# Placement of the second image's statistics gathering within the last step of the first image

A Trainium2 kernel in raw Bass, reviewed for correctness before it was run.

## The reference

~~~python
import numpy as np
import jax
import jax.numpy as jnp
def _softmax(x, axis=-1):
    return jax.nn.softmax(x, axis=axis)
def _gelu(x):
    return jax.nn.gelu(x, approximate=True)
def _silu(x):
    return jax.nn.silu(x)
def _sigmoid(x):
    return jax.nn.sigmoid(x)
def _layernorm(x, axis=-1, eps=1e-05):
    m = jnp.mean(x, axis=axis, keepdims=True)
    v = jnp.var(x, axis=axis, keepdims=True)
    return (x - m) / jnp.sqrt(v + eps)
def _scatter_add(tgt, idx, src, axis=0):
    return tgt.at[idx].add(src)
def _segment_sum(src, seg, n):
    return jax.ops.segment_sum(src, seg, n)
kernel_name = 'mk_conv_preact_d1_conv_nhwc384_r2_3da043'
def setup_inputs(seed: int=0):
    np.random.seed(seed)
    _w = jnp.asarray
    def _rec_inputs():
        import jax
        import jax.numpy as jnp
        _gk = jax.random.key(seed)
        x = 0.0001064 + 1 * jax.random.normal(jax.random.fold_in(_gk, 1), (2, 128, 128, 192), jnp.float32)
        return x
    x = _rec_inputs()
    def _L0_conv_setup():
        import jax, jax.numpy as jnp
        import numpy as np
        WINDOW = (1, 5, 20)
        FILL = 1.0
        def box_sum(x, axis, w):
            if w == 1:
                return x
            lo = w // 2
            hi = w - lo - 1
            xm = jnp.moveaxis(x, axis, -1)
            shp = xm.shape
            xr = xm.reshape(-1, 1, shp[-1])
            k = jnp.ones((1, 1, w), x.dtype)
            y = jax.lax.conv_general_dilated(xr, k, window_strides=(1,), padding=[(lo, hi)])
            return jnp.moveaxis(y.reshape(shp), -1, axis)
        key = jax.random.key(seed)
        x = jax.random.normal(key, (2, 128, 128, 192), dtype=jnp.float32)
        return {'x': x}
    _L0_conv_all = _L0_conv_setup()
    _L0_conv_in = {k: v for k, v in _L0_conv_all.items() if k in ()}
    del _L0_conv_all
    return {'x': x}
def reference(x):
    import jax
    import jax.numpy as jnp
    def _L0_conv_ref(x):
        import jax, jax.numpy as jnp
        import numpy as np
        WINDOW = (1, 5, 20)
        FILL = 1.0
        def box_sum(x, axis, w):
            if w == 1:
                return x
            lo = w // 2
            hi = w - lo - 1
            xm = jnp.moveaxis(x, axis, -1)
            shp = xm.shape
            xr = xm.reshape(-1, 1, shp[-1])
            k = jnp.ones((1, 1, w), x.dtype)
            y = jax.lax.conv_general_dilated(xr, k, window_strides=(1,), padding=[(lo, hi)])
            return jnp.moveaxis(y.reshape(shp), -1, axis)
        w0, w1, w2 = WINDOW
        s = box_sum(box_sum(x, 1, w0), 2, w1)
        num = box_sum(s * s, 3, w2)
        d = box_sum(box_sum(box_sum(x * x, 1, w0), 2, w1), 3, w2)
        c0 = box_sum(jnp.ones((x.shape[1],), x.dtype), 0, w0)
        c1 = box_sum(jnp.ones((x.shape[2],), x.dtype), 0, w1)
        norm = c0[:, None] * c1[None, :]
        denum = d * norm[None, :, :, None]
        return jnp.nan_to_num(num / denum, nan=FILL)
    def _gn(v, G=32, eps=1e-05):
        B_, H_, W_, C_ = v.shape
        g = v.reshape(B_, H_, W_, G, C_ // G)
        m = jnp.mean(g, axis=(1, 2, 4), keepdims=True)
        s = jnp.var(g, axis=(1, 2, 4), keepdims=True)
        return ((g - m) / jnp.sqrt(s + eps)).reshape(v.shape)
    def _ln_c(v, eps=1e-06):
        m = jnp.mean(v, axis=-1, keepdims=True)
        s = jnp.var(v, axis=-1, keepdims=True)
        return (v - m) / jnp.sqrt(s + eps)
    def _ln_t(v, eps=1e-05):
        m = jnp.mean(v, axis=-1, keepdims=True)
        s = jnp.var(v, axis=-1, keepdims=True)
        return (v - m) / jnp.sqrt(s + eps)
    def _to_tokens(v):
        B_, H_, W_, C_ = v.shape
        return v.reshape(B_, H_ * W_, C_)
    def _from_tokens(t, like):
        return t.reshape(like.shape)
    x = x + _L0_conv_ref(_gn(x))
    return x
_drawn_inputs = setup_inputs
def setup_inputs(seed=0):
    import zlib
    import numpy as np
    out = dict(_drawn_inputs(seed))
    spreads = {}
    factors = {}
    for name, (base, spread) in spreads.items():
        noise = np.random.default_rng([zlib.crc32(name.encode()), seed]).standard_normal(out[name].shape)
        drawn = base * np.exp(spread * noise) if base else spread * noise
        out[name] = jnp.asarray(drawn.astype(out[name].dtype))
    for name, factor in factors.items():
        out[name] = (out[name] * factor).astype(out[name].dtype)
    return out
~~~

## The kernel before

This version passed the check below.

~~~python
from contextlib import ExitStack
import concourse.bass as bass
from concourse import mybir
F32 = mybir.dt.float32
ALU = mybir.AluOpType
ACT = mybir.ActivationFunctionType
AX = mybir.AxisListType
BATCH, ROWS, W, C = 2, 128, 128, 192
GROUPS = 32
GC = C // GROUPS
W_WIN, C_WIN = 5, 20
W_LO = W_WIN // 2
C_LO = C_WIN // 2
C_HI = C_WIN - C_LO - 1
EPS = 1e-5
TINY = 1e-26
CA = 128
CB = C - CA
NA = CA + C_LO
B0 = CA - C_HI - 1
NB = C - B0
PAIR = 2
STEP = 8
PPS = STEP // PAIR
STEPS = ROWS // STEP
TOTAL = BATCH * STEPS
PAIRS = STEPS * PPS
PCOLS = PAIR * C
TILES = PCOLS // 128
QUAD = 2
RING = 4
AHEAD = ((3,), (4,), (5,), (6,)), ((), (4,), (5,), (6, 7))
NONE = ((), (), (), ())
RAW = 10
SLOTS = RAW + STEPS
HOME = (RAW, 0)
LOADS = 8
LOAD_STEPS = STEPS // LOADS
SUMMED = PPS - 1
PADDED = C_LO + C + C_HI
SUM_STEPS = 2
KEEP_WARM = 32
BLOCK = 32
BLOCKS = ROWS // BLOCK
SPB = BLOCK // STEP
LATE_SETS = ((0, 3), (1, 2))
TRIPLES = (2 * BLOCKS, 2 * len(LATE_SETS))
COUNT = tuple(ROWS * GC // n for n in TRIPLES)
ACT_GROUPS = 8
DVE_GROUPS = GROUPS - ACT_GROUPS
ACT_COUNT = ROWS * GC
FROM = (7, 10)
REST = 12
LEFT = [(0, g) for g in range(PPS * (REST - FROM[0]), DVE_GROUPS)] \
    + [(1, g) for g in range(PPS * (REST - FROM[1]), DVE_GROUPS)]
MEASURED = REST + -(-len(LEFT) // (2 * PPS))
ACT_FROM = 10
ACT_SUMS = 4
ACT_STEPS = 2 * ACT_GROUPS // ACT_SUMS
POOL_FROM, POOL_TO = 10, 14
MEAN_AT, VAR_AT = (STEPS - 1, 1), (STEPS - 1, 3)
TK=(15,0)
def static(v):
    return isinstance(v, int)
def wait_count(eng, sem, count):
    if not static(count) or count > 0:
        eng.wait_ge(sem, count)
def window_ratio_kernel(nc, x, out):
    ctx = ExitStack()
    with ctx:
        sb = lambda name, shape: ctx.enter_context(nc.sbuf_tensor(name, shape, F32))
        ps = lambda name: ctx.enter_context(nc.psum_tensor(name, [128, 512], F32))
        sem = lambda name: ctx.enter_context(nc.semaphore(name))
        xs = sb("xs", [128, SLOTS * STEP, C])
        xc = sb("xc", [128, RING, PCOLS])
        xc2 = sb("xc2", [128, RING, PCOLS])
        s2 = [sb(f"s2_{i}", [128, PCOLS]) for i in range(2)]
        u = [sb(f"u_{i}", [128, PCOLS]) for i in range(2)]
        q = [sb(f"q_{i}", [128, PCOLS]) for i in range(2)]
        t1 = sb("t1", [128, PPS, PCOLS])
        t2 = sb("t2", [128, QUAD, PCOLS])
        b5 = sb("b5", [128, W])
        b5d = sb("b5d", [128, W])
        b20a = sb("b20a", [128, NA])
        b20b = sb("b20b", [128, PAIR, NB])
        b20a_r = [sb(f"b20a_r{b}", [128, NA]) for b in range(BATCH)]
        b20b_r = [sb(f"b20b_r{b}", [128, PAIR, NB]) for b in range(BATCH)]
        mean_c = [sb(f"mean_c{b}", [128, C]) for b in range(BATCH)]
        averager = [sb(f"averager{b}", [128, 128]) for b in range(BATCH)]
        c1_row = sb("c1_row", [128, W])
        c1_mean = sb("c1_mean", [128, PCOLS])
        tiny_bias = sb("tiny_bias", [128, 1])
        wins = sb("wins", [128, 2, PAIR, PADDED])
        padded = wins[:, 0, :, :]
        win_a = wins[:, 1, :, :]
        unused = wins[:, :, :, :].rearrange("p i r c -> p (i r c)")[:, 0:ACT_COUNT]\
            .rearrange("p (r c) -> p r c", c=GC)
        act_sums = sb("act_sums", [128, 2, ACT_GROUPS])
        act_m2 = sb("act_m2", [128, ACT_GROUPS])
        win_b = sb("win_b", [128, PAIR, PADDED])
        inv_var_g = sb("inv_var_g", [128, GROUPS])
        inv_var_c = sb("inv_var_c", [128, C])
        triples = [sb(f"triples{b}", [128, GROUPS, TRIPLES[b], 3]) for b in range(BATCH)]
        dev = sb("dev", [128, GROUPS, TRIPLES[0]])
        mean_sum = sb("mean_sum", [128, GROUPS])
        dev_sum = sb("dev_sum", [128, GROUPS])
        m2_sum = sb("m2_sum", [128, GROUPS])
        ssq_c = sb("ssq_c", [128, C])
        inv_var = sb("inv_var", [128, 2])
        S = [ps("S0"), ps("S1")]
        U = [ps("U0"), ps("U1")]
        D = [ps("D0"), ps("D1")]
        N = [ps("N0"), ps("N1")]
        mean_ps = D[1][:, PCOLS:PCOLS + GROUPS]
        var_ps = D[1][:, PCOLS + GROUPS:PCOLS + GROUPS + 2]
        var_g_ps = D[1][:, PCOLS + GROUPS + 2:PCOLS + 2 * GROUPS + 2]
        c1_mean_ps = N[1][:, 0:PCOLS]
        loaded0 = [sem(f"loaded0_{j}") for j in range(LOADS)]
        loaded1 = [sem(f"loaded1_{j}") for j in range(len(LATE_SETS))]
        raw_kept = sem("raw_kept")
        c1_mean_in_psum = sem("c1_mean_in_psum")
        c1_mean_ready = sem("c1_mean_ready")
        raw_centred = sem("raw_centred")
        consts_ready = sem("consts_ready")
        pool_own = sem("pool_own")
        dve_own = sem("dve_own")
        mean_sum_ready = sem("mean_sum_ready")
        mean_in_psum = sem("mean_in_psum")
        ssq_ready = sem("ssq_ready")
        var_in_psum = sem("var_in_psum")
        mean_ready = sem("mean_ready")
        b20_ready = sem("b20_ready")
        inv_var_c_ready = sem("inv_var_c_ready")
        scaled = sem("scaled")
        win2_ready = sem("win2_ready")
        win4_ready = sem("win4_ready")
        win_step = sem("win_step")
        summed_ready = sem("summed_ready")
        xc_ready = sem("xc_ready")
        xc2_ready = sem("xc2_ready")
        s_ready = sem("s_ready")
        u_ready = sem("u_ready")
        s2_ready = sem("s2_ready")
        us_ready = sem("us_ready")
        d_ready = sem("d_ready")
        n_ready = sem("n_ready")
        r0_ready = sem("r0_ready")
        q_ready = sem("q_ready")
        measured = sem("measured")
        act_measured = sem("act_measured")
        t1_ready = sem("t1_ready")
        t2_ready = sem("t2_ready")
        ratio_ready = sem("ratio_ready")
        out_ready = sem("out_ready")
        stored = [sem("stored0"), sem("stored1")]
        block = ctx.enter_context(nc.Block())
        def is_summed(t, k, b):
            return b == 1 and k == SUMMED and not (static(t) and t == TOTAL - 1)
        def u_count(t, k, b):
            if b == 0:
                return PPS * t + k + 1
            return PAIRS + (PPS - 1) * (t - STEPS) + k + 1 - (k == SUMMED and is_summed(t, k, b))
        def u_count_before(t, k, back, b):
            return u_count(t - (k < back), (k - back) % PPS, b)
        def x_rows(n, b, pairs=1):
            return xs[:, bass.ds((n - b * PAIRS) * PAIR + HOME[b] * STEP, pairs * PAIR), :]
        def dram_rows(t, b, n, pairs):
            return t[b, bass.ds((n - b * PAIRS) * PAIR, pairs * PAIR), :, :].rearrange("h w c -> w h c")
        def raw_box(n, pairs=1):
            flat = xs[:, 0:RAW * STEP, :].rearrange("p r c -> p (r c)")
            return flat[:, bass.ds(n * PCOLS, pairs * PCOLS)]
        def centre(eng, ops, n, k, b):
            wait_count(eng, s_ready, n - RING + 1)
            wait_count(eng, xc2_ready, n - RING + 1)
            for c0, c1 in ((0, CA), (CA, C)):
                to = xc[:, k % RING, PAIR * c0:PAIR * c1].rearrange("p (r c) -> p r c", r=PAIR)
                mean = mean_c[b][:, c0:c1].unsqueeze(1).to_broadcast([128, PAIR, c1 - c0])
                last = ops.tensor_tensor(to, x_rows(n, b)[:, :, c0:c1], mean, ALU.subtract)
            last.then_inc(xc_ready, 1)
        @block.sync
        def _(sp):
            for j in range(LOADS):
                sp.dma_start(x_rows(j * LOAD_STEPS * PPS, 0, LOAD_STEPS * PPS),
                             dram_rows(x, 0, j * LOAD_STEPS * PPS, LOAD_STEPS * PPS)).then_inc(loaded0[j], 16)
            def store(t, b, parity):
                sp.wait_ge(out_ready, (PPS // QUAD) * (t + 1))
                sp.dma_start(dram_rows(out, b, t * PPS, PPS), x_rows(PPS * t, b, PPS)).then_inc(stored[parity], 16)
            def load1(t):
                arrived = next(loaded1[j] for j, blocks in enumerate(LATE_SETS) if t // SPB in blocks)
                sp.dma_start(x_rows(PAIRS + PPS * t, 1, PPS), dram_rows(x, 1, PAIRS + PPS * t, PPS)).then_inc(arrived, 16)
            for t in range(STEPS):
                if t < RAW:
                    sp.wait_ge(s2_ready, PPS * (t + 1))
                    load1(t)
                if 0 < t <= STEPS - RAW:
                    sp.wait_ge(stored[(t - 1) % 2], 16 * ((t - 1) // 2 + 1))
                    load1(RAW + t - 1)
                store(t, 0, t % 2)
            with sp.Fori(STEPS // 2, STEPS - 1) as i:
                store(2 * i, 1, 0)
                store(2 * i + 1, 1, 1)
            store(TOTAL - 2, 1, 0)
            for k in range(PPS):
                n = PPS * (TOTAL - 1) + k
                sp.wait_ge(out_ready, (PPS // QUAD) * (TOTAL - 1) + k + 1)
                sp.dma_start(dram_rows(out, 1, n, 1), x_rows(n, 1)).then_inc(stored[1], 16)
            sp.wait_ge(stored[0], 16 * TOTAL // 2)
            sp.wait_ge(stored[1], 16 * (TOTAL // 2 - 1 + PPS))
        def wait_loaded1(eng, j):
            eng.wait_ge(loaded1[j], 16 * SPB * len(LATE_SETS[j]))
        @block.gpsimd
        def _(pool):
            own = [0]
            def band(ap, conditions):
                nc.gpsimd.memset(ap, 1.0).then_inc(pool_own, 1)
                own[0] += 1
                for base, channel, pattern in conditions:
                    pool.wait_ge(pool_own, own[0])
                    nc.gpsimd.affine_select(out=ap, in_=ap, compare_op=ALU.is_ge, fill=0.0, base=base,
                                            pattern=pattern, channel_multiplier=channel)\
                      .then_inc(pool_own, 1)
                    own[0] += 1
            band(b5[:, :], [(W_LO, -1, [[1, W]]), (W_LO, 1, [[-1, W]])])
            band(b20a[:, :], [(C_HI, -1, [[1, NA]]), (C_LO, 1, [[-1, NA]])])
            band(b20b[:, :, :], [
                (B0 - CA + C_HI, -1, [[CB, PAIR], [1, NB]]), (CA - B0 + C_LO, 1, [[-CB, PAIR], [-1, NB]]),
                (0, 1, [[-CB, PAIR], [0, NB]]), (CB - 1, -1, [[CB, PAIR], [0, NB]])])
            pool.wait_ge(pool_own, own[0])
            nc.gpsimd.memset(averager[1][:, :], 1.0 / (TRIPLES[1] * 128))
            nc.gpsimd.memset(averager[0][:, :], 1.0 / (TRIPLES[0] * 128)).then_inc(consts_ready, 1)
            def centre_raw(n):
                box = raw_box(n, QUAD).rearrange("p (n w) -> p n w", n=QUAD)
                nc.gpsimd.tensor_tensor(box, box, c1_mean[:, :].unsqueeze(1).to_broadcast([128, QUAD, PCOLS]),
                                        ALU.subtract).then_inc(raw_centred, 1)
            def sum_fours(t):
                i = t - STEPS + 1
                pool.wait_ge(xc2_ready, PPS * t + SUMMED + 1)
                pool.wait_ge(inv_var_c_ready, 1)
                for c0, c1 in ((0, CA), (CA, C)):
                    source = xc2[:, SUMMED, PAIR * c0:PAIR * c1].rearrange("p (r c) -> p r c", r=PAIR)
                    last = nc.gpsimd.tensor_tensor(
                        padded[:, :, C_LO + c0:C_LO + c1], source,
                        inv_var_c[:, c0:c1].unsqueeze(1).to_broadcast([128, PAIR, c1 - c0]), ALU.mult)
                last.then_inc(scaled, 1)
                pool.wait_ge(scaled, i)
                n = C + 18
                nc.gpsimd.tensor_tensor(win_a[:, :, 0:n], padded[:, :, 0:n], padded[:, :, 1:n + 1], ALU.add)\
                  .then_inc(win2_ready, 1)
                pool.wait_ge(win2_ready, i)
                n = C + 16
                nc.gpsimd.tensor_tensor(win_b[:, :, 0:n], win_a[:, :, 0:n], win_a[:, :, 2:n + 2], ALU.add)\
                  .then_inc(win4_ready, 1)
            def step(t, b, raw=False, squaring=False):
                for k in range(0, PPS, QUAD):
                    if raw:
                        centre_raw(PPS * t + k)
                    for m in range(k + QUAD, k + 2 * QUAD):
                        if b and m == PPS + 1:
                            sum_fours(t)
                        centre(pool, nc.gpsimd, PPS * t + m, m, b)
                        if squaring:
                            n = PPS * t + m
                            pool.wait_ge(xc_ready, n + 1)
                            pool.wait_ge(xc2_ready, n)
                            pool.wait_ge(u_ready, n - RING + 1)
                            part = m % RING
                            nc.gpsimd.tensor_tensor(xc2[:, part, :], xc[:, part, :], xc[:, part, :], ALU.mult)\
                              .then_inc(xc2_ready, 1)
            for j in range(LOADS):
                pool.wait_ge(loaded0[j], 16)
            pool.wait_ge(raw_kept, PPS * RAW)
            pool.wait_ge(mean_ready, 1)
            for n in range(QUAD):
                centre(pool, nc.gpsimd, n, n, 0)
            pool.wait_ge(c1_mean_ready, 1)
            step(0, 0, True)
            with pool.Fori(1, RAW) as t:
                step(t, 0, True)
            with pool.Fori(POOL_FROM, POOL_TO) as t:
                step(t, 0, squaring=True)
            with pool.Fori(POOL_TO, STEPS - 1) as t:
                step(t, 0)
            for n in (PAIRS - 2, PAIRS - 1):
                centre(pool, nc.gpsimd, n, n, 0)
            for j in range(len(LATE_SETS)):
                wait_loaded1(pool, j)
            pool.wait_ge(act_measured, 2 * ACT_GROUPS)
            nc.gpsimd.memset(padded[:, :, :], 0.0).then_inc(pool_own, 1)
            pool.wait_ge(pool_own, own[0] + 1)
            pool.wait_ge(mean_ready, 2)
            for n in (PAIRS, PAIRS + 1):
                centre(pool, nc.gpsimd, n, n, 1)
            with pool.Fori(STEPS, TOTAL - 1) as t:
                step(t, 1)
            for n in (2 * PAIRS - 2, 2 * PAIRS - 1):
                centre(pool, nc.gpsimd, n, n, 1)
        @block.scalar
        def _(act):
            def square_xc(t, buf):
                act.wait_ge(xc_ready, t + 1)
                wait_count(act, u_ready, PPS * (t - 1))
                nc.scalar.activation(xc2[buf][:, :, :], xc[buf][:, :, :], ACT.Square).then_inc(xc2_ready, 1)
            def square_s(t, k, raw):
                n = PPS * t + k
                if raw:
                    act.wait_ge(raw_centred, (PPS // QUAD) * t + k // QUAD + 1)
                    source = raw_box(n)
                else:
                    act.wait_ge(s_ready, n + 1)
                    source = S[k % 2][:, 0:PCOLS]
                wait_count(act, n_ready, n - 1)
                nc.scalar.activation(s2[k % 2][:, :], source, ACT.Square).then_inc(s2_ready, 1)
            def keep_u(t, k, b):
                n = PPS * t + k
                act.wait_ge(u_ready, u_count(t, k, b))
                wait_count(act, d_ready, n - 1)
                nc.scalar.activation(u[k % 2][:, :], U[k % 2][:, 0:PCOLS], ACT.Copy).then_inc(us_ready, 1)
            def take_root(n, k):
                act.wait_ge(d_ready, n + 1)
                wait_count(act, t2_ready, n - 1)
                nc.scalar.activation(q[k % 2][:, :], D[k % 2][:, 0:PCOLS], ACT.Abs_reciprocal_sqrt,
                                     bias=tiny_bias[:, 0:1]).then_inc(r0_ready, 1)
            def square_root(n, k):
                act.wait_ge(r0_ready, n + 1)
                nc.scalar.activation(q[k % 2][:, :], q[k % 2][:, :], ACT.Square).then_inc(q_ready, 1)
            def square_xc(t, k, b):
                n = PPS * t + k
                if static(t) and (t, k) == (POOL_TO, 2):
                    act.wait_ge(xc2_ready, n)
                act.wait_ge(xc_ready, n + 1)
                if b and k == SUMMED:
                    act.wait_ge(d_ready, n - RING + 1)
                else:
                    wait_count(act, u_ready, u_count(t - 1, k, b))
                nc.scalar.activation(xc2[:, k % RING, :], xc[:, k % RING, :], ACT.Square).then_inc(xc2_ready, 1)
            def measure(kind, i):
                first = HOME[1] * STEP
                g = DVE_GROUPS + i
                nc.scalar.activation(unused, xs[:, first:first + ROWS, bass.ds(g * GC, GC)],
                                     (ACT.Identity, ACT.Square)[kind], scale=-1.0, bias=xs[:, first, bass.ds(g * GC, 1)],
                                     accum_out=act_sums[:, kind, bass.ds(i, 1)])\
                  .then_inc(act_measured, 1)
            def step(t, b, raw=False, to_raw=False, last=False, ahead=None, measuring=None):
                def measure_of_step(j):
                    i = ACT_SUMS * (t - ACT_FROM) + j
                    if False:
                        act.wait_ge(act_measured, i)
                    measure(measuring, i - measuring * ACT_GROUPS)
                b_next = 1 if static(t) and t == STEPS - 1 else b
                for k in range(PPS):
                    n = PPS * t + k
                    end = k == PPS - 1
                    if not (last and end):
                        square_s(t + end, (k + 1) % PPS, to_raw if end else raw)
                        if not is_summed(t, k + 1, b):
                            keep_u(t + end, (k + 1) % PPS, b_next if end else b)
                    take_root(n, k)
                    for m in (ahead or AHEAD[b])[k]:
                        square_xc(t + m // PPS, m % PPS, b_next if m >= PPS else b)
                    square_root(n, k)
                    if measuring is not None:
                        measure_of_step(k)
            act.wait_ge(consts_ready, 2)
            nc.scalar.activation(q[0][:, 0:1], tiny_bias[:, 0:1], ACT.Abs_reciprocal_sqrt)
            for n in range(PPS * RAW):
                act.wait_ge(s_ready, n + 1)
                nc.scalar.activation(raw_box(n), S[n % 2][:, 0:PCOLS], ACT.Copy).then_inc(raw_kept, 1)
            square_xc(0, 0, 0)
            act.wait_ge(c1_mean_in_psum, 1)
            nc.scalar.activation(c1_mean[:, :], c1_mean_ps, ACT.Copy).then_inc(c1_mean_ready, 1)
            square_xc(0, 1, 0)
            keep_u(0, 0, 0)
            square_s(0, 0, True)
            step(0, 0, True, True, ahead=((2, 3), (4,), (5,), (6,)))
            with act.Fori(1, RAW - 1) as t:
                step(t, 0, True, True)
            step(RAW - 1, 0, True, False, ahead=((3,), (4,), (5,), ()))
            for j in range(len(LATE_SETS)):
                wait_loaded1(act, j)
            with act.Fori(ACT_FROM, ACT_FROM + ACT_STEPS // 2) as t:
                step(t, 0, ahead=NONE, measuring=0)
            with act.Fori(ACT_FROM + ACT_STEPS // 2, POOL_TO - 1) as t:
                step(t, 0, ahead=NONE, measuring=1)
            step(POOL_TO - 1, 0, ahead=((), (), (), (6,)), measuring=1)
            step(STEPS - 2, 0)
            step(STEPS - 1, 0, ahead=((3,),(),(4,),(5,6)))
            step(STEPS, 1, ahead=((3,), (4,), (5,), (6, 7)))
            with act.Fori(STEPS + 1, TOTAL - 1) as t:
                step(t, 1)
            step(TOTAL - 1, 1, last=True, ahead=NONE)
        @block.tensor
        def _(pe):
            def box5(bank, data, k, weights):
                for j in range(TILES):
                    tile = data[:, k % RING, 128 * j:128 * (j + 1)]
                    mm = nc.tensor.matmul(bank[k % 2][:, 128 * j:128 * (j + 1)], tile, weights[:, :],
                                          start=True, stop=True)
                return mm
            def box5_raw(n):
                for r in range(PAIR):
                    row, half = (HOME[0] * STEP) + PAIR * n + r, slice(CB * r, CB * (r + 1))
                    nc.tensor.matmul(S[n % 2][:, 128 * r:128 * (r + 1)], xs[:, row, 0:CA], b5[:, :],
                                     start=True, stop=True)
                    mm = nc.tensor.matmul(S[n % 2][half, 128 * PAIR:PCOLS], xs[:, row, CA:C], b5[:, :],
                                          start=True, stop=True)
                return mm
            def first_stage(t, k, b, raw=False):
                n = PPS * t + k
                if not raw:
                    pe.wait_ge(xc_ready, n + 1)
                    wait_count(pe, s2_ready, n - 1)
                    box5(S, xc, k, b5).then_inc(s_ready, 1)
                if is_summed(t, k, b):
                    return
                pe.wait_ge(xc2_ready, n + 1)
                wait_count(pe, us_ready, u_count_before(t, k, 2, b))
                box5(U, xc2, k, b5d).then_inc(u_ready, 1)
            def box20(bank, data, b):
                o = bank[:, 0:PCOLS].rearrange("p (r c) -> p r c", r=PAIR)
                nc.tensor.matmul(o[:, 0, 0:NA], data[:, 0:128], b20a_r[b][:, :], start=True, stop=False,
                                 skip_group_check=True)
                nc.tensor.matmul(o[:, 1, 0:NA], data[:, 128:256], b20a_r[b][:, :], start=False, stop=False,
                                 skip_group_check=True)
                return nc.tensor.matmul(o[:, :, B0:C], data[:, 256:384], b20b_r[b][:, :, :], start=False, stop=True,
                                        skip_group_check=True)
            def second_stage(t, k, b, extra=None):
                n = PPS * t + k
                wait_count(pe, t1_ready, n - 1)
                if is_summed(t, k, b):
                    pe.wait_ge(summed_ready, t - STEPS + 1)
                    mm = nc.tensor.matmul(D[k % 2][:, 0:PCOLS], b5d[:, :], xc2[:, k, :], start=True, stop=True)
                else:
                    pe.wait_ge(us_ready, u_count(t, k, b))
                    mm = box20(D[k % 2], u[k % 2], b)
                if extra is not None:
                    mm = extra()
                mm.then_inc(d_ready, 1)
                pe.wait_ge(s2_ready, n + 1)
                wait_count(pe, t2_ready, n - 1)
                box20(N[k % 2], s2[k % 2], b).then_inc(n_ready, 1)
            def average_means(b):
                pe.wait_ge(mean_sum_ready, b + 1)
                return nc.tensor.matmul(mean_ps, averager[b][:, :], mean_sum[:, :], start=True, stop=True)
            def average_squares(b):
                pe.wait_ge(ssq_ready, b + 1)
                if b:
                    nc.tensor.matmul(var_g_ps, averager[0][:, :], ssq_c[:, 0:C:GC], start=True, stop=True)
                column = averager[0][:, 0:1]
                nc.tensor.matmul(var_ps[:, 0:1], ssq_c[:, 0:CA], column, start=True, stop=True)
                for r in range(PAIR):
                    mm = nc.tensor.matmul(var_ps[CB * r:CB * (r + 1), 1:2], ssq_c[:, CA:C], column,
                                          start=True, stop=True)
                return mm
            def spread_c1_mean():
                for r in range(PAIR):
                    cols, half = slice(128 * r, 128 * (r + 1)), slice(CB * r, CB * (r + 1))
                    nc.tensor.matmul(c1_mean_ps[:, cols], mean_c[0][0:1, 0:CA], c1_row[0:1, :],
                                     start=True, stop=True)
                    mm = nc.tensor.matmul(c1_mean_ps[half, 128 * PAIR:PCOLS], mean_c[0][0:1, CA:C], c1_row[0:1, :],
                                          start=True, stop=True)
                return mm
            def step(t, b, raw=False, to_raw=False, last=False, begun=False, extras=None):
                b_next = 1 if static(t) and t == STEPS - 1 else b
                for k in range(PPS):
                    end = k == PPS - 1
                    if not (last and end or begun and k == 0):
                        first_stage(t + end, (k + 1) % PPS, b_next if end else b, to_raw if end else raw)
                    second_stage(t, k, b, extras.get((t, k)) if extras else None)
            pe.wait_ge(consts_ready, 2)
            for n in range(PPS * RAW):
                if n % (PPS * LOAD_STEPS) == 0:
                    pe.wait_ge(loaded0[n // (PPS * LOAD_STEPS)], 16)
                wait_count(pe, raw_kept, n - 1)
                box5_raw(n).then_inc(s_ready, 1)
            for _ in range(KEEP_WARM):
                nc.tensor.matmul(N[0][:, 0:W], b5[:, :], b5[:, :], start=True, stop=True)
            average_means(0).then_inc(mean_in_psum, 1)
            pe.wait_ge(mean_ready, 1)
            spread_c1_mean().then_inc(c1_mean_in_psum, 1)
            first_stage(0, 0, 0, True)
            average_squares(0).then_inc(var_in_psum, 1)
            first_stage(0, 1, 0, True)
            pe.wait_ge(c1_mean_ready, 1)
            pe.wait_ge(b20_ready, 1)
            step(0, 0, True, True, begun=True)
            with pe.Fori(1, RAW - 1) as t:
                step(t, 0, True, True)
            pe.wait_ge(raw_kept, PPS * RAW)
            step(RAW - 1, 0, True, False)
            with pe.Fori(RAW, MEAN_AT[0]) as t:
                step(t, 0)
            for t in range(MEAN_AT[0], STEPS):
                step(t, 0, extras={MEAN_AT: lambda: average_means(1), VAR_AT: lambda: average_squares(1)})
            pe.wait_ge(b20_ready, 2)
            with pe.Fori(STEPS, TOTAL - 1) as t:
                step(t, 1)
            step(TOTAL - 1, 1, last=True)
        @block.vector
        def _(dve):
            own = [0]
            def link(ins):
                own[0] += 1
                ins.then_inc(dve_own, 1)
                dve.wait_ge(dve_own, own[0])
            def measure(b, j, g0, count):
                for g in range(count):
                    home = HOME[b] * STEP
                    rows = xs[:, home:home + ROWS, bass.ds((g0 + g) * GC, GC)]\
                        .rearrange("p (a r) c -> p a r c", r=BLOCK)
                    if b:
                        first, second = LATE_SETS[j]
                        rows = rows[:, first:second + 1:second - first, :, :]
                    else:
                        rows = rows[:, j, :, :]
                    to = triples[b][:, bass.ds(g0 + g, 1), 2 * j:2 * j + 2, :]
                    last = nc.vector.bn_stats(to.rearrange("p g a b -> p (g a b)"), rows)
                return last
            def sum_triples(b):
                nc.vector.tensor_reduce(mean_sum[:, :], triples[b][:, :, :, 1], AX.X, ALU.add)\
                  .then_inc(mean_sum_ready, 1)
                nc.vector.tensor_reduce(m2_sum[:, :], triples[b][:, :, :, 2], AX.X, ALU.add)
            def spread_mean(b):
                mean_g = mean_ps.unsqueeze(2)
                nc.vector.tensor_copy(mean_c[b][:, :].rearrange("p (g c) -> p g c", g=GROUPS),
                                      mean_g.to_broadcast([128, GROUPS, GC])).then_inc(mean_ready, 1)
                link(nc.vector.tensor_tensor(dev[:, :, 0:TRIPLES[b]], triples[b][:, :, :, 1],
                                             mean_g.to_broadcast([128, GROUPS, TRIPLES[b]]), ALU.subtract))
            def sum_squares(b):
                d = dev[:, :, 0:TRIPLES[b]]
                by_channel = lambda a: a[:, :].unsqueeze(2).to_broadcast([128, GROUPS, GC])
                link(nc.vector.tensor_tensor(d, d, d, ALU.mult))
                link(nc.vector.tensor_reduce(dev_sum[:, :], d, AX.X, ALU.add))
                nc.vector.scalar_tensor_tensor(ssq_c[:, :].rearrange("p (g c) -> p g c", g=GROUPS),
                                               by_channel(dev_sum), float(COUNT[b]), by_channel(m2_sum),
                                               ALU.mult, ALU.add).then_inc(ssq_ready, 1)
            def fold_variance(b):
                link(nc.vector.tensor_scalar(inv_var[:, :], var_ps, 1.0 / COUNT[0], EPS, ALU.mult, ALU.add))
                link(nc.vector.reciprocal(inv_var[:, :], inv_var[:, :]))
                nc.vector.tensor_scalar(b20a_r[b][:, :], b20a[:, :], inv_var[:, 0:1], None, ALU.mult)
                nc.vector.tensor_scalar(b20b_r[b][:, :, :], b20b[:, :, :], inv_var[:, 1:2], None, ALU.mult)\
                  .then_inc(b20_ready, 1)
            def spread_inverse():
                link(nc.vector.tensor_scalar(inv_var_g[:, :], var_g_ps, 1.0 / COUNT[0], EPS, ALU.mult, ALU.add))
                link(nc.vector.reciprocal(inv_var_g[:, :], inv_var_g[:, :]))
                nc.vector.tensor_copy(inv_var_c[:, :].rearrange("p (g c) -> p g c", g=GROUPS),
                                      inv_var_g[:, :].unsqueeze(2).to_broadcast([128, GROUPS, GC]))\
                  .then_inc(inv_var_c_ready, 1)
            def sum_windows(t):
                done = SUM_STEPS * (t - STEPS)
                boxed = xc2[:, SUMMED, :].rearrange("p (r c) -> p r c", r=PAIR)
                dve.wait_ge(win4_ready, t - STEPS + 1)
                for i, (to, source, shift, n) in enumerate(((win_a, win_b, 4, C + 8), (boxed, win_a, 8, C))):
                    nc.vector.tensor_tensor(to[:, :, 0:n], source[:, :, 0:n], source[:, :, shift:shift + n],
                                            ALU.add).then_inc(win_step, 1)
                    dve.wait_ge(win_step, done + i + 1)
                nc.vector.tensor_tensor(boxed, boxed, win_b[:, :, 16:16 + C], ALU.add).then_inc(summed_ready, 1)
            def quotient(n, k):
                dve.wait_ge(q_ready, n + 1)
                nc.vector.scalar_tensor_tensor(t1[:, k, :], D[k % 2][:, 0:PCOLS], -TINY, q[k % 2][:, :],
                                               ALU.add, ALU.mult).then_inc(t1_ready, 1)
                dve.wait_ge(n_ready, n + 1)
                nc.vector.scalar_tensor_tensor(t2[:, k % QUAD, :], N[k % 2][:, 0:PCOLS], TINY, q[k % 2][:, :],
                                               ALU.add, ALU.mult).then_inc(t2_ready, 1)
            def finish(n, k, b, pairs, count):
                flat = lambda a: a.rearrange("p a b -> p (a b)")
                ratio = flat(t1[:, k:k + pairs, :])
                rows = flat(x_rows(n, b, pairs))
                dve.wait_ge(t2_ready, n + pairs)
                nc.vector.scalar_tensor_tensor(ratio, ratio, 2.0, flat(t2[:, k % QUAD:k % QUAD + pairs, :]),
                                               ALU.add, ALU.mult).then_inc(ratio_ready, 1)
                dve.wait_ge(ratio_ready, count)
                nc.vector.scalar_tensor_tensor(rows, ratio, 1.0, rows, ALU.min, ALU.add).then_inc(out_ready, 1)
            def step(t, b, before=None, after=None, last=False):
                for k in range(PPS):
                    n = PPS * t + k
                    if before and (t, k) in before:
                        before[t, k]()
                    if k == 1 and is_summed(t, SUMMED, b):
                        sum_windows(t)
                    quotient(n, k)
                    if after:
                        after(k)
                    if last:
                        finish(n, k, b, 1, (PPS // QUAD) * t + k + 1)
                    elif k % QUAD == QUAD - 1:
                        finish(n + 1 - QUAD, k + 1 - QUAD, b, QUAD, (PPS // QUAD) * t + k // QUAD + 1)
            nc.vector.memset(tiny_bias[:, :], -TINY)
            link(nc.vector.memset(c1_row[:, :], float(W_WIN)))
            for e in range(W_LO):
                for w in (e, W - 1 - e):
                    last = nc.vector.memset(c1_row[:, w:w + 1], float(W_LO + 1 + e))
            link(last)
            dve.wait_ge(consts_ready, 1)
            nc.vector.scalar_tensor_tensor(b5d[:, :], b5[:, :], -1.0, c1_row[:, :], ALU.mult, ALU.mult)\
              .then_inc(consts_ready, 1)
            for j in range(BLOCKS):
                for load in range(j * LOADS // BLOCKS, (j + 1) * LOADS // BLOCKS):
                    dve.wait_ge(loaded0[load], 16)
                last = measure(0, j, 0, GROUPS)
            link(last)
            sum_triples(0)
            dve.wait_ge(mean_in_psum, 1)
            spread_mean(0)
            sum_squares(0)
            dve.wait_ge(var_in_psum, 1)
            fold_variance(0)
            def measure1(j, g):
                measure(1, j, g, 1).then_inc(measured, 1)
            def take_act_sums():
                dve.wait_ge(act_measured, 2 * ACT_GROUPS)
                to = triples[1][:, DVE_GROUPS:GROUPS, :, :]
                by_triple = lambda a: a.unsqueeze(2).to_broadcast([128, ACT_GROUPS, TRIPLES[1]])
                total, squares = act_sums[:, 0, :], act_sums[:, 1, :]
                shift = xs[:, HOME[1] * STEP, DVE_GROUPS * GC:C:GC]
                link(nc.vector.tensor_tensor(act_m2[:, :], total, total, ALU.mult))
                nc.vector.scalar_tensor_tensor(to[:, :, :, 1], by_triple(total), -1.0 / ACT_COUNT, by_triple(shift),
                                               ALU.mult, ALU.add)
                link(nc.vector.scalar_tensor_tensor(act_m2[:, :], act_m2[:, :], -1.0 / ACT_COUNT, squares,
                                                    ALU.mult, ALU.add))
                link(nc.vector.tensor_scalar(to[:, :, :, 2], by_triple(act_m2[:, :]), 1.0 / TRIPLES[1], None,
                                             ALU.mult))
            with dve.Fori(0, FROM[0]) as t:
                step(t, 0)
            wait_loaded1(dve, 0)
            with dve.Fori(FROM[0], FROM[1]) as t:
                step(t, 0, after=lambda k: measure1(0, PPS * (t - FROM[0]) + k))
            wait_loaded1(dve, 1)
            with dve.Fori(FROM[1], REST) as t:
                step(t, 0, after=lambda k: (measure1(0, PPS * (t - FROM[0]) + k),
                                            measure1(1, PPS * (t - FROM[1]) + k)))
            def take_mean():
                dve.wait_ge(r0_ready, PPS * MEAN_AT[0] + MEAN_AT[1] + 1)
                spread_mean(1)
            def take_variance():
                dve.wait_ge(r0_ready, PPS * VAR_AT[0] + VAR_AT[1] + 1)
                fold_variance(1)
                spread_inverse()
            def take_sums():
                take_act_sums()
                dve.wait_ge(measured, len(LATE_SETS) * DVE_GROUPS)
                sum_triples(1)
            for t in range(REST, STEPS):
                pairs = [LEFT[2 * p:2 * p + 2] for p in range(PPS * (t - REST), PPS * (t - REST + 1))]
                step(t, 0, before={TK: take_sums, MEAN_AT: take_mean,
                                   VAR_AT: take_variance},
                     after=lambda k: sum_squares(1) if (t, k) == MEAN_AT else
                     [measure1(j, g) for j, g in pairs[k]])
            with dve.Fori(STEPS, TOTAL - 1) as t:
                step(t, 1)
            step(TOTAL - 1, 1, last=True)
def kernel(x):
    import numpy as np
    import concourse.bacc as bacc
    from concourse.bass_utils import run_bass_kernel_spmd
    nc = bacc.Bacc("TRN2", target_bir_lowering=False, num_devices=1)
    x = np.ascontiguousarray(x)
    x_dram = nc.dram_tensor("x", x.shape, F32, kind="ExternalInput").ap()
    out_dram = nc.dram_tensor("out", x.shape, F32, kind="ExternalOutput").ap()
    window_ratio_kernel(nc, x_dram, out_dram)
    r = run_bass_kernel_spmd(nc, [{"x": x}], core_ids=[0])
    return r.results[0]["out"]
~~~

## The change

The kernel computes a windowed similarity ratio on group-normalised input for two images. While the first image is processed, the second image's group statistics are measured in the background. The change moves the collection of those statistics (`take_sums`) one pair later in step 15, from pair 0 to pair 1. The vector engine would then start pair 0's quotient work sooner and gather the partial sums just before the mean is spread.

~~~diff
--- before.py
+++ after.py
@@ -58,9 +58,9 @@
 ACT_SUMS = 4
 ACT_STEPS = 2 * ACT_GROUPS // ACT_SUMS
 POOL_FROM, POOL_TO = 10, 14
 MEAN_AT, VAR_AT = (STEPS - 1, 1), (STEPS - 1, 3)
-TK=(15,0)
+TK=(15,1)
 def static(v):
     return isinstance(v, int)
 def wait_count(eng, sem, count):
     if not static(count) or count > 0:
~~~

## The check

The check is the build for the chip, then a run in the instruction-level simulator with its race detector on. The run must end, and the outputs must be finite and agree with the reference within bounds. The ways it can end:

A. it passes
B. a data race: two accesses to the same memory (SBUF, PSUM or DRAM) that nothing orders, a PSUM bank conflict among them
C. a semaphore race: a wait that different increments can meet, or an increment or clear that is not ordered with a wait and can change what the wait sees
D. deadlock or hang: instructions wait on each other for ever, whether the build finds the cycle, the simulator stops, or the run times out
E. NaN or inf turns up in an output or on the way
F. wrong values: finite, but they differ from the reference by more than the check allows
G. a read of memory that was never written or still holds another tile's data, or an access out of bounds
H. the build refuses the kernel: no space, an operand or instruction that the hardware rules do not allow, or a check of the builder such as low-precision accumulation
I. the chip stops the program with an error

## The review, before the run

**Least trusted place: the vector engine's hook table.** The constants give `STEPS = 128 // 8 = 16`, so `MEAN_AT = (STEPS - 1, 1)` is `(15, 1)` and `VAR_AT` is `(15, 3)`. The change sets `TK=(15,1)`. The hooks are passed as a dict literal, `before={TK: take_sums, MEAN_AT: take_mean, VAR_AT: take_variance}`.

Two of its keys are now equal, and Python keeps the later value. The table becomes `{(15,1): take_mean, (15,3): take_variance}`. `take_sums` has no other caller, so neither `take_act_sums` nor `sum_triples(1)` is emitted.

**mean_sum_ready.** The only increment is in `sum_triples`. Image 0 calls it directly, for count 1. Image 1 called it only through `take_sums`, so the count stays at 1. On the tensor engine, `average_means(1)` runs `pe.wait_ge(mean_sum_ready, b + 1)`, which needs 2. It can never be met.

**Who stops behind it**, with n = 4·15 + 1 = 61:
- PE: `second_stage(15, 1)` issues `box20` into D[1], then blocks inside `extra()`. `mm.then_inc(d_ready, 1)` sits on the matmul after that wait, so `d_ready` stays at 61.
- ACT: `take_root(61)` waits for `d_ready` ≥ 62. `r0_ready` stays at 61.
- DVE: `take_mean` waits for `r0_ready` ≥ 4·15 + 1 + 1 = 62. The quotient for pair 61 is never reached.
- Pool: it finishes image 0, since its last `centre` waits need `s_ready` 59 and 60. It clears `padded`, then stops at `pool.wait_ge(mean_ready, 2)`. That increment is in `spread_mean(1)`, behind DVE's stop.
- SP: `store(15, 0, ...)` needs `out_ready` ≥ 32. Only 30 have been posted.

All five engines are blocked, and no queued instruction can raise `mean_sum_ready`. The skill page "Debugging Trainium Hangs" lists an unsatisfiable semaphore wait as a kernel-level cause of hangs.

**Would the order have worked with distinct hooks?** Yes, if `take_sums` ran before `take_mean` on DVE. `sum_triples(1)` would then post its increment ahead of the `r0_ready` wait. The intended schedule is sound; the shared key is what loses it.

**Could another failure come first?**
- Lost waits: `take_sums` also held DVE's waits on `act_measured` and `measured`. Before the stop, DVE touches nothing of image 1 that those waits guarded. Its image-1 writes into `xs` come after `STEPS`.
- `wins`: ACT's scratch `unused` shares it with Pool's `padded` memset. Pool keeps its own `act_measured` wait of 2·8 = 16, and ACT posts 4 steps × 4 = 16. Safe.
- Unwritten reads: `triples[1][:, DVE_GROUPS:GROUPS]` and the image-1 sums would be unwritten or stale. Their readers on DVE, `spread_mean(1)` and `sum_squares(1)`, lie behind the blocked `take_mean`, and PE's `average_means(1)`, which reads `mean_sum`, is held by its own wait.
- Measurement hooks: `LEFT` has 4 + 16 = 20 entries, consumed in steps 12 to 14. Step 15's slices are empty and index nothing out of range.
- PSUM: `mean_ps` shares D[1] with pair 61's result. The matmul that would write it never issues, and ACT's read is still gated by `d_ready`.
- SBUF, shapes, dtypes and legality: allocations are untouched, and no new instruction form appears. The build has no reason to refuse the kernel for space or operands.
- Numerics: output for image 0 stops after pair 59, so no final comparison is reached.

Steps 0 to 14 and pair 0 of step 15 otherwise keep the order of the version that passed.

Chances: A 1%, B 1%, C 0.5%, D 96%, E 0.3%, F 0.4%, G 0.5%, H 0.2%, I 0.1%.

Forecast: D.

## The result

The version deadlocked.

~~~text
DeadlockException: Deadlock detected!
simulate(): machine quiescent with 11 timeline(s) still parked — deadlock:
  core 0 I-123: parked on SemWait { wait: SyncWait { sync_type: semaphore, id: 144, ant_name: Some("out_ready"), wait_mode: sem_ge_imm, wait_value: Some(32), wait_reg: None }, receive_overhead_ns: 0 }
  core 0 I-1286: parked on SemWait { wait: SyncWait { sync_type: semaphore, id: 135, ant_name: Some("d_ready"), wait_mode: sem_ge_imm, wait_value: Some(62), wait_reg: None }, receive_overhead_ns: 4 }
  core 0 I-2133: parked on DeviceAcquire { device: Engine { engine: PE, component: WAIT_STAGE }, role: OTHER, parts: DeviceParts { mask: 65535, mode: 0 } }
  core 0 I-2133: parked on SemWait { wait: SyncWait { sync_type: semaphore, id: 117, ant_name: Some("mean_sum_ready"), wait_mode: sem_ge_imm, wait_value: Some(2), wait_reg: None }, receive_overhead_ns: 29 }
  core 0 I-2135: parked on DeviceAcquire { device: Engine { engine: PE, component: WAIT_STAGE }, role: OTHER, parts: DeviceParts { mask: 65535, mode: 0 } }
  core 0 I-3042: parked on SemWait { wait: SyncWait { sync_type: semaphore, id: 137, ant_name: Some("r0_ready"), wait_mode: sem_ge_imm, wait_value: Some(62), wait_reg: None }, receive_overhead_ns: 7 }
  core 0 I-3043: parked on DeviceAcquire { device: Engine { engine: DVE, component: WAIT_STAGE }, role: OTHER, parts: DeviceParts { mask: 65535, mode: 0 } }
  core 0 I-3045: parked on DeviceAcquire { device: Engine { engine: DVE, component: WAIT_STAGE }, role: OTHER, parts: DeviceParts { mask: 65535, mode: 0 } }
  core 0 I-518: parked on SemWait { wait: SyncWait { sync_type: semaphore, id: 121, ant_name: Some("mean_ready"), wait_mode: sem_ge_imm, wait_value: Some(2), wait_reg: None }, receive_overhead_ns: 8 }
  The program has branches, so an instruction said to be still to come may never run.
  Core 0: PE is stuck at I-2133 (Matmult, kernel.py:443): mean_sum_ready (Sem117) is 1 and must be >= 2. Everything found on this core that adds to it has run; DVE I-2522 (TensorReduce, kernel.py:519) is the last in program order.
  Core 0: ACT is stuck at I-1286 (EventSemaphore, just before kernel.py:321): d_ready (Sem135) is 61 and must be >= 62. PE I-2133 (Matmult, kernel.py:443) would add 1, but PE is stuck at it; 10 more instructions would add to it.
  Core 0: PL is stuck at I-518 (EventSemaphore, just before kernel.py:178): mean_ready (Sem121) is 1 and must be >= 2. DVE I-3042 (TensorCopy, kernel.py:524) would add 1, but DVE is stuck at it.
[cut]
~~~

## Why

The edit changes one constant, `TK=(15,0)` to `TK=(15,1)`. With `STEPS` = 128 // 8 = 16, `MEAN_AT` is `(STEPS - 1, 1)`, which is also `(15, 1)`. The vector engine's hooks are the dict literal `before={TK: take_sums, MEAN_AT: take_mean, VAR_AT: take_variance}`. Two of its keys are now equal, so Python silently keeps the later value. What remains is `take_mean` at `(15, 1)` and `take_variance` at `(15, 3)`. `take_sums` has no other caller, so `take_act_sums` and `sum_triples(1)` are never emitted.

`mean_sum_ready` is raised only in `sum_triples`. Image 0 calls it directly, so the count reaches 1. The call for image 1 is gone, so no second increment exists in the program. The tool agrees: the semaphore "is 1 and must be >= 2", and "Everything found on this core that adds to it has run", with a TensorReduce on DVE as the last in program order.

The waits follow from code order in step 15, where pair 61 is 4·15 + 1.

- PE, in `second_stage`, issues `box20` for pair 61 and then calls `extra()`, which is `average_means(1)`. Its matmul waits for `mean_sum_ready` >= 2. The `d_ready` increment of pair 61 sits on that same matmul, because `mm = extra()` replaces `mm`. So `d_ready` stays at 61.
- ACT, in `take_root`, waits for `d_ready` >= 62 before it raises `r0_ready` for pair 61.
- DVE, in `take_mean`, waits for `r0_ready` >= 62 before `spread_mean(1)`. That TensorCopy carries the second `mean_ready` increment.
- Pool waits for `mean_ready` >= 2 after finishing image 0's centring.
- The wait for `out_ready` >= 32 matches `store(15, 0, ...)`, since (4 // 2)·16 = 32. The missing increments belong to DVE work behind `take_mean`.

The other four waits lead back to PE, and PE waits for an instruction that does not exist. This is a missing producer, not a ring of engines each holding what the next one needs.

No repair is shown. The smallest one the evidence supports is to restore `TK=(15,0)`. That text is the version that passed; the repair as a separate edit is not run. It cures the cause: the keys differ again, `take_sums` is emitted, and its increment precedes the `r0_ready` wait in DVE order.

To keep the later place, one hook at `(15, 1)` would have to call `take_sums()` and then `take_mean()` (not run). By the code, DVE would then post `mean_sum_ready` before it waits for `r0_ready`. Its own waits could be met: `act_measured` reaches 4·4 = 16, and `measured` reaches 20 + 8 + 20 = 48.

A distinct key later than `MEAN_AT`, such as `(15, 2)`, should not help (not run). DVE would wait for `r0_ready` first, and the increment PE needs would lie behind that wait.

Lowering PE's threshold to 1 would remove this stop and leave the loss in place (not run). By the code, PE would then average the first image's sums, because `mean_sum` would never be rewritten, and `spread_mean(1)` would read the part of `triples[1]` that `take_act_sums` never wrote. The pool engine, the PSUM layout and the loads have nothing to do with the fault.

The dict collision is read from the code; the tool shows only its consequence. The report is cut, so it does not settle what else was printed. No run shows whether the merged hook would pass or save time.

## On a chip

Yes, by the code the chip would hang too: PE waits for a count of 2 that no emitted instruction produces, and the other engines wait behind it. The skill page "Debugging Trainium Hangs" names an unsatisfiable semaphore wait as a cause of kernel hangs, which end in an execution timeout; no chip run is shown.

## The review in hindsight

The review was right in letter and cause. The deciding step was evaluating both keys as numbers and then reading the table as Python builds it: "Two of its keys are now equal, and Python keeps the later value." From there it counted the one remaining increment of `mean_sum_ready` against PE's need for 2.

Its chain matches the report value for value: `d_ready` stuck at 61 with 62 wanted, `r0_ready` wanted at 62, `mean_ready` wanted at 2, `out_ready` wanted at 32. It noticed that `extra()` replaces the matmul that carries `d_ready`, which is why ACT stops as well. It also separated the intended schedule, which by its reading works if `take_sums` runs before `take_mean` (not run), from the lost call. No real flaw shows against the printed evidence.

## What to carry to other kernels

When a change moves a constant that serves as a dictionary key, evaluate every key of that table. Equal keys in a literal drop the earlier entry without an error, and every instruction and semaphore increment it would have emitted goes with it. For each hook that carries an increment, count the increments actually emitted against the largest wait on that semaphore. When a report says that everything adding to a semaphore has already run, look for a producer that was never emitted before looking for a cycle.
